# Last feed-forward tile split into two column halves, with its own gating, residual, layernorm and store tail

A Trainium2 kernel in raw Bass for eight cores, reviewed for correctness before it was run.

## The reference

~~~python
import numpy as np
import jax
import jax.numpy as jnp
def _softmax(x, axis=-1):
    return jax.nn.softmax(x, axis=axis)
def _gelu(x):
    return jax.nn.gelu(x, approximate=True)
def _silu(x):
    return jax.nn.silu(x)
def _sigmoid(x):
    return jax.nn.sigmoid(x)
def _layernorm(x, axis=-1, eps=1e-5):
    m = jnp.mean(x, axis=axis, keepdims=True)
    v = jnp.var(x, axis=axis, keepdims=True)
    return (x - m) / jnp.sqrt(v + eps)
def _scatter_add(tgt, idx, src, axis=0):
    return tgt.at[idx].add(src)
def _segment_sum(src, seg, n):
    return jax.ops.segment_sum(src, seg, n)
kernel_name = 'mk_seq_postln_d1_jaxref_1024_752de4'
def setup_inputs(seed: int = 0):
    np.random.seed(seed)
    _w = jnp.asarray
    def _L0_attn_setup():
        import jax, jax.numpy as jnp
        import numpy as np
        D_MODEL = 1024
        B, S = (4, 4096)
        def _linear_scan(x_scan, a):
            def combine(l, r):
                al, xl = l
                ar, xr = r
                return (al * ar, ar * xl + xr)
            _, h = jax.lax.associative_scan(combine, (a, x_scan), axis=1)
            return h
        key = jax.random.key(seed)
        ks = jax.random.split(key, 4)
        scale = 1.0 / np.sqrt(D_MODEL)
        return {'x': jax.random.normal(ks[0], (B, S, D_MODEL), dtype=jnp.float32), 'Wg': jax.random.normal(ks[1], (D_MODEL, D_MODEL), dtype=jnp.float32) * scale, 'bg': jnp.zeros((D_MODEL,), dtype=jnp.float32), 'Wv': jax.random.normal(ks[2], (D_MODEL, D_MODEL), dtype=jnp.float32) * scale, 'bv': jnp.zeros((D_MODEL,), dtype=jnp.float32), 'Wd': jax.random.normal(ks[3], (D_MODEL, D_MODEL), dtype=jnp.float32) * scale, 'bd': jnp.ones((D_MODEL,), dtype=jnp.float32)}
    _L0_attn_in = _L0_attn_setup()
    def _L0_ffn_setup():
        import jax, jax.numpy as jnp
        import numpy as np
        DIM = 1024
        def _reference_tuple_inner(x, W_r, W_k, W_v, mu_r, mu_k):
            B, T, C = x.shape
            x_prev = jnp.concatenate([jnp.zeros((B, 1, C), x.dtype), x[:, :-1, :]], axis=1)
            xr = mu_r * x + (1.0 - mu_r) * x_prev
            xk = mu_k * x + (1.0 - mu_k) * x_prev
            r = jax.nn.sigmoid(jnp.einsum('btc,dc->btd', xr, W_r))
            k = jnp.einsum('btc,dc->btd', xk, W_k)
            k_act = jnp.square(jax.nn.relu(k))
            out = r * jnp.einsum('btc,dc->btd', k_act, W_v)
            new_state = x[:, -1, :]
            return (out, new_state)
        key = jax.random.key(seed)
        ks = jax.random.split(key, 6)
        B, T, C = (8, 2048, DIM)
        x = jax.random.normal(ks[0], (B, T, C), dtype=jnp.float32)
        s = 1.0 / np.sqrt(C)
        W_r = jax.random.uniform(ks[1], (C, C), jnp.float32, -s, s)
        W_k = jax.random.uniform(ks[2], (C, C), jnp.float32, -s, s)
        W_v = jax.random.uniform(ks[3], (C, C), jnp.float32, -s, s)
        mu_r = jax.random.uniform(ks[4], (C,), jnp.float32)
        mu_k = jax.random.uniform(ks[5], (C,), jnp.float32)
        return {'x': x, 'W_r': W_r, 'W_k': W_k, 'W_v': W_v, 'mu_r': mu_r, 'mu_k': mu_k}
    _L0_ffn_in = _L0_ffn_setup()
    _d = {
        "L0_attn_x": _L0_attn_in["x"],
        "L0_attn_Wg": _L0_attn_in["Wg"],
        "L0_attn_bg": _L0_attn_in["bg"],
        "L0_attn_Wv": _L0_attn_in["Wv"],
        "L0_attn_bv": _L0_attn_in["bv"],
        "L0_attn_Wd": _L0_attn_in["Wd"],
        "L0_attn_bd": _L0_attn_in["bd"],
        "L0_ffn_W_r": _L0_ffn_in["W_r"],
        "L0_ffn_W_k": _L0_ffn_in["W_k"],
        "L0_ffn_W_v": _L0_ffn_in["W_v"],
        "L0_ffn_mu_r": _L0_ffn_in["mu_r"],
        "L0_ffn_mu_k": _L0_ffn_in["mu_k"],
    }
    _x0 = _d["L0_attn_x"]
    _d["L0_attn_x"] = jax.random.normal(jax.random.fold_in(jax.random.key(seed), 1), (8, 4096, 1024), dtype=_x0.dtype)
    del _x0
    return _d
def reference(L0_attn_x, L0_attn_Wg, L0_attn_bg, L0_attn_Wv, L0_attn_bv, L0_attn_Wd, L0_attn_bd, L0_ffn_W_r, L0_ffn_W_k, L0_ffn_W_v, L0_ffn_mu_r, L0_ffn_mu_k):
    def _L0_attn_ref(x, Wg, bg, Wv, bv, Wd, bd):
        import jax, jax.numpy as jnp
        import numpy as np
        D_MODEL = 1024
        B, S = (4, 4096)
        def _linear_scan(x_scan, a):
            def combine(l, r):
                al, xl = l
                ar, xr = r
                return (al * ar, ar * xl + xr)
            _, h = jax.lax.associative_scan(combine, (a, x_scan), axis=1)
            return h
        g = jnp.einsum('bsd,de->bse', x, Wg) + bg
        v = jnp.einsum('bsd,de->bse', x, Wv) + bv
        d = jnp.einsum('bsd,de->bse', x, Wd) + bd
        x_scan = jax.nn.sigmoid(g) * jnp.tanh(v)
        a = 0.001 + 0.998 * jax.nn.sigmoid(d)
        return _linear_scan(x_scan, a)
    def _L0_ffn_ref(x, W_r, W_k, W_v, mu_r, mu_k):
        import jax, jax.numpy as jnp
        import numpy as np
        DIM = 1024
        def _reference_tuple_inner(x, W_r, W_k, W_v, mu_r, mu_k):
            B, T, C = x.shape
            x_prev = jnp.concatenate([jnp.zeros((B, 1, C), x.dtype), x[:, :-1, :]], axis=1)
            xr = mu_r * x + (1.0 - mu_r) * x_prev
            xk = mu_k * x + (1.0 - mu_k) * x_prev
            r = jax.nn.sigmoid(jnp.einsum('btc,dc->btd', xr, W_r))
            k = jnp.einsum('btc,dc->btd', xk, W_k)
            k_act = jnp.square(jax.nn.relu(k))
            out = r * jnp.einsum('btc,dc->btd', k_act, W_v)
            new_state = x[:, -1, :]
            return (out, new_state)
        return _reference_tuple_inner(x, W_r, W_k, W_v, mu_r, mu_k)[0]
    x = L0_attn_x
    x = _layernorm(x + _L0_attn_ref(x, L0_attn_Wg, L0_attn_bg, L0_attn_Wv, L0_attn_bv, L0_attn_Wd, L0_attn_bd), axis=-1)
    x = _layernorm(x + _L0_ffn_ref(x, L0_ffn_W_r, L0_ffn_W_k, L0_ffn_W_v, L0_ffn_mu_r, L0_ffn_mu_k), axis=-1)
    return x
~~~

## The kernel before

This version passed the check below.

~~~python
import contextlib
import numpy as np
import concourse.bass as bass
import concourse.mybir as mybir
from concourse.bass_utils import run_bass_kernel_spmd
F32 = mybir.dt.float32
BF16 = mybir.dt.bfloat16
AF = mybir.ActivationFunctionType
ALU = mybir.AluOpType
D = 1024
NB = 8
T = 8
N = 512
SEQ = T * N
EPS = 1e-5
UNITS = [(t, k) for k in range(NB) for t in (0, 1)] + [(t, k) for t in range(2, T) for k in range(NB)]
UIDX = {tk: u for u, tk in enumerate(UNITS)}
NU = len(UNITS)
NSLOT = NU + NB * T
END = NSLOT + 7
STAT_AT = {0: 17, 1: 22, 2: 27}
STAT_AT.update({t: 8 * t + 9 for t in range(3, T)})
STAT_AT.update({T + t: NU + 8 * t + 9 for t in range(T)})
Q_STATS = {s: q for q, s in STAT_AT.items()}
Q_FIRST = {s + 1: q for q, s in STAT_AT.items()}
Q_SECOND = {s + 2: q for q, s in STAT_AT.items()}
Q_THIRD = {s + 3: q for q, s in STAT_AT.items()}
Q_FOURTH = {s + 4: q for q, s in STAT_AT.items()}
SUM_AT = {}
SQ_AT = {}
for t in range(T):
    for k in range(4):
        free = {1: 18, 2: 23}.get(t, 0)
        SUM_AT.setdefault(max(free, UIDX[(t, 4 + k)] + 1), []).append((t, k))
        SQ_AT.setdefault(max(free, UIDX[(t, 2 * k + 1)] + 2), []).append((t, k))
        SUM_AT.setdefault(NU + 8 * t + 8, []).append((T + t, k))
        SQ_AT.setdefault(NU + 8 * t + (7, 8, 9, 9)[k], []).append((T + t, k))
MIX_AT = {}
for k in range(NB):
    MIX_AT.setdefault(NU - 8 + k, []).append((0, k))
for t in range(1, T):
    for k in range(NB):
        MIX_AT.setdefault(NU + 8 * (t - 1) + min(k, 6), []).append((t, k))
ZUSE = {0: (0, 1), 1: (1, 1), 2: (2, 1), 3: (0, 2), 4: (1, 2), 5: (0, 3), 6: (1, 3), 7: (0, 4)}
def build_nc():
    nc = bass.Bass("TRN2", target_bir_lowering=False)
    xt = nc.dram_tensor("xt", [T, 128, NB * N], F32, kind="ExternalInput").ap()
    wg_d = nc.dram_tensor("wg", [128, 8192], F32, kind="ExternalInput").ap()
    wv_d = nc.dram_tensor("wv", [128, 8192], F32, kind="ExternalInput").ap()
    wd_d = nc.dram_tensor("wd", [128, 8192], F32, kind="ExternalInput").ap()
    wr_d = nc.dram_tensor("wr", [128, 8192], F32, kind="ExternalInput").ap()
    wk_d = nc.dram_tensor("wk", [128, 8192], F32, kind="ExternalInput").ap()
    wo_d = nc.dram_tensor("wvf", [128, 8192], F32, kind="ExternalInput").ap()
    bpk_d = nc.dram_tensor("bpk", [128, 40], F32, kind="ExternalInput").ap()
    yt = nc.dram_tensor("yt", [T, 128, NB * N], F32, kind="ExternalOutput").ap()
    y1d = nc.dram_tensor("y1d", [128, NB * SEQ], F32, kind="Internal").ap()
    y1d3 = y1d.rearrange("p (k n) -> p k n", k=NB)
    es = contextlib.ExitStack()
    with es:
        def sb(name, shape, dt, stack=es):
            return stack.enter_context(nc.sbuf_tensor(name, shape, dt))
        wrb = sb("wrb", [128, 8192], BF16)
        wkb = sb("wkb", [128, 8192], BF16)
        wob = sb("wob", [128, 8192], BF16)
        z0 = sb("z0", [128, NB * (N + 1)], F32)
        z1 = sb("z1", [128, NB * (N + 1)], F32)
        xbf = [sb("xbf0", [128, NB * N], BF16), sb("xbf1", [128, NB * N], BF16)]
        xra = sb("xra", [128, NB * N], BF16)
        y1a = sb("y1a", [128, NB * (N + 1)], F32)
        dif = sb("dif", [128, 2 * N], F32)
        zs = sb("zs", [128, 4 * N], BF16)
        zq = sb("zq", [128, NB * N], BF16)
        var = sb("var", [128, N], F32)
        bpk = sb("bpk_s", [128, 40], F32)
        ones = sb("ones", [128, 128], BF16)
        carry = sb("carry", [128, NB], F32)
        eps = sb("eps", [128, 1], F32)
        part_a = contextlib.ExitStack()
        wgb = sb("wgb", [128, 8192], BF16, part_a)
        wvb = sb("wvb", [128, 8192], BF16, part_a)
        wdb = sb("wdb", [128, 8192], BF16, part_a)
        xres = sb("xres", [128, 4 * N], F32, part_a)
        sg = sb("sg", [128, 3 * N], F32, part_a)
        aa = sb("aa", [128, 3 * N], F32, part_a)
        part_a.close()
        rb = [sb("r0", [128, NB * N], F32), sb("r1", [128, NB * N], F32)]
        kab = [sb("kab0", [128, NB * N], BF16), sb("kab1", [128, NB * N], BF16)]
        xrb = sb("xrb", [128, NB * N], BF16)
        rl = sb("rl", [128, 2 * N], F32)
        bank = [es.enter_context(nc.psum_tensor(f"b{i}", [128, N], F32)) for i in range(6)]
        psm = es.enter_context(nc.psum_tensor("psm", [128, N], F32))
        psq = es.enter_context(nc.psum_tensor("psq", [128, N], F32))
        def sem(name):
            return es.enter_context(nc.semaphore(name))
        s_const, s_bpk = sem("const"), sem("bpk_in")
        s_wa = [sem(f"wa{k}") for k in range(NB)]
        s_wr, s_wk, s_wo = sem("wr_in"), sem("wk_in"), sem("wo_in")
        s_xbf = [sem(f"xbf{i}_in") for i in range(3)]
        s_xres = [sem(f"xres{i}_in") for i in range(4)]
        s_st = [[sem(f"z{i}_out{h}") for h in range(2)] for i in range(3)]
        s_y1 = [sem(f"y1_{k}_in") for k in range(NB)]
        s_yo = [[sem(f"y{i}_out{h}") for h in range(2)] for i in range(2)]
        s_trio, s_grp, s_stat = sem("trio"), sem("grp"), sem("stat")
        s_sg, s_tv, s_sd = sem("sg_done"), sem("tv_done"), sem("sd_done")
        s_msq, s_rs, s_zq = sem("msq"), sem("rs"), sem("zq_done")
        s_rl, s_kab, s_r = sem("rl_done"), sem("kab_done"), sem("r_done")
        s_xs, s_scan, s_var, s_sub, s_app = sem("xs"), sem("scan"), sem("var_done"), sem("sub"), sem("app")
        s_dif, s_mix, s_om = sem("dif_done"), sem("mix"), sem("om")
        s_aff, s_car, s_z, s_zs, s_res = sem("aff"), sem("car"), sem("z_add"), sem("zs_done"), sem("res_add")
        block = es.enter_context(nc.Block())
        zx = wkb[:, :].bitcast(F32)
        y1buf = [y1a, z1]
        xk = [xbf[0], xbf[1]]
        xr = [xra, xrb]
        xin = [xbf[0], xbf[1], xra]
        def blk(t, k):
            return t[:, k * N:(k + 1) * N]
        def ring(t, i, n):
            return t[:, (i % n) * N:(i % n + 1) * N]
        def zcols(q, lo, hi):
            if q >= T:
                return rb[(q - T) % 2][:, lo * N:hi * N]
            if ZUSE[q][0] == 2:
                return zx[:, lo * N:hi * N]
            return (z0, z1)[ZUSE[q][0]][:, lo * N:hi * N]
        def z3(q, h):
            return zcols(q, 4 * h, 4 * h + 4).rearrange("p (k n) -> p k n", k=4)
        def y1now(t, k):
            return y1buf[t % 2][:, k * (N + 1) + 1:(k + 1) * (N + 1)]
        def y1prev(t, k):
            return y1buf[t % 2][:, k * (N + 1):k * (N + 1) + N]
        mean4 = bass.AP(psm, 0, [[N, 128], [0, 4], [1, N]])
        rstd4 = bass.AP(psq, 0, [[N, 128], [0, 4], [1, N]])
        def wt(w, k, kc):
            return w[:, (k * 8 + kc) * 128:(k * 8 + kc + 1) * 128]
        @block.sync
        def _(sp):
            sp.dma_start(out=bpk[:, :], in_=bpk_d).then_inc(s_bpk, 16)
            def load_res(u):
                t, k = UNITS[u]
                if u >= 4:
                    sp.wait_ge(s_z, u - 3)
                sp.dma_start(out=ring(xres, u, 4), in_=xt[t][:, k * N:(k + 1) * N]).then_inc(s_xres[u % 4], 16)
            def load_y1(t, k):
                b, n = ZUSE[t]
                sp.wait_ge(s_st[b][k // 4], 16 * n)
                if t == 0:
                    sp.wait_ge(s_const, 4)
                    sp.dma_start(out=y1now(0, k), in_=y1d3[:, k, 0:N]).then_inc(s_y1[k], 16)
                    return
                b, n = ZUSE[t - 1]
                sp.wait_ge(s_st[b][k // 4], 16 * n)
                if t == 1:
                    sp.wait_ge(s_st[1][0], 16 * ZUSE[6][1])
                    sp.wait_ge(s_st[1][1], 16 * ZUSE[6][1])
                else:
                    sp.wait_ge(s_res, 8 * (t - 2) + k + 1)
                sp.dma_start(out=y1buf[t % 2][:, k * (N + 1):(k + 1) * (N + 1)],
                             in_=y1d3[:, k, t * N - 1:(t + 1) * N]).then_inc(s_y1[k], 16)
            def store(q, h):
                sp.wait_ge(s_app, 2 * q + h + 1)
                if q < T:
                    sp.dma_start(out=y1d3[:, 4 * h:4 * h + 4, q * N:(q + 1) * N],
                                 in_=z3(q, h)).then_inc(s_st[ZUSE[q][0]][h], 16)
                else:
                    sp.dma_start(out=yt[q - T][:, 4 * h * N:(4 * h + 4) * N],
                                 in_=zcols(q, 4 * h, 4 * h + 4)).then_inc(s_yo[(q - T) % 2][h], 16)
            for u in range(3):
                load_res(u)
            for s in range(END):
                if s + 3 < NU:
                    load_res(s + 3)
                if s in Q_THIRD:
                    store(Q_THIRD[s], 0)
                if s in Q_FOURTH:
                    store(Q_FOURTH[s], 1)
                if s == 40:
                    for k in range(NB):
                        load_y1(0, k)
                if s == NU - 1:
                    for k in range(NB):
                        load_y1(1, k)
                if s >= NU and (s - NU) // 8 + 1 < T:
                    t, j = (s - NU) // 8 + 1, (s - NU) % 8
                    if t >= 2:
                        for k in ((0, 1, 2), (3, 4), (5, 6, 7))[j] if j < 3 else ():
                            load_y1(t, k)
            for i in range(2):
                for h in range(2):
                    sp.wait_ge(s_yo[i][h], 16 * (T // 2))
        @block.gpsimd
        def _(g):
            g.memset(ones[:, :], 1.0 / D).then_inc(s_const, 1)
            g.memset(carry[:, :], 0.0).then_inc(s_const, 1)
            g.memset(eps[:, :], EPS).then_inc(s_const, 1)
            g.memset(bass.AP(y1a, 0, [[NB * (N + 1), 128], [N + 1, NB]]), 0.0).then_inc(s_const, 1)
            def load_x(t, h):
                if t >= 3:
                    last = UIDX[(t - 3, NB - 1)]
                    g.wait_ge(s_trio, 3 * last + 3)
                g.dma_start(out=xin[t % 3][:, 4 * h * N:(4 * h + 4) * N],
                            in_=xt[t][:, 4 * h * N:(4 * h + 4) * N]).then_inc(s_xbf[t % 3], 16)
            def load_wa(k):
                cols = slice(k * 1024, (k + 1) * 1024)
                g.dma_start(out=wgb[:, cols], in_=wg_d[:, cols]).then_inc(s_wa[k], 16)
                g.dma_start(out=wvb[:, cols], in_=wv_d[:, cols]).then_inc(s_wa[k], 16)
                g.dma_start(out=wdb[:, cols], in_=wd_d[:, cols]).then_inc(s_wa[k], 16)
            load_x(0, 0)
            load_x(0, 1)
            load_wa(0)
            load_x(1, 0)
            load_x(1, 1)
            for k in range(1, NB):
                load_wa(k)
                if k == 4:
                    load_x(2, 0)
                    load_x(2, 1)
            def affine(u):
                g.wait_ge(s_sd, u + 1)
                g.tensor_scalar(out=ring(aa, u, 3), in0=ring(aa, u, 3), scalar1=0.998, scalar2=0.001,
                                op0=ALU.mult, op1=ALU.add).then_inc(s_aff, 1)
            def z_add(u):
                t, k = UNITS[u]
                g.wait_ge(s_scan, u + 1)
                zb = zcols(t, k, k + 1)
                g.tensor_copy(out=carry[:, k:k + 1], in_=zb[:, N - 1:N]).then_inc(s_car, 1)
                g.wait_ge(s_car, u + 1)
                g.wait_ge(s_xres[u % 4], 16 * (u // 4 + 1))
                g.tensor_tensor(out=zb, in0=zb, in1=ring(xres, u, 4), op=ALU.add).then_inc(s_z, 1)
            def pair_sum(q, k):
                if q < T:
                    g.wait_ge(s_z, UIDX[(q, 4 + k)] + 1)
                else:
                    g.wait_ge(s_res, 8 * (q - T) + 4 + k + 1)
                if q >= 1:
                    g.wait_ge(s_stat, q)
                g.tensor_tensor(out=blk(zs, k), in0=zcols(q, k, k + 1), in1=zcols(q, 4 + k, 5 + k),
                                op=ALU.add).then_inc(s_zs, 1)
            def res_add(t, k):
                g.wait_ge(s_om, 8 * t + k + 1)
                zb = blk(rb[t % 2], k)
                g.tensor_tensor(out=zb, in0=zb, in1=y1now(t, k), op=ALU.add).then_inc(s_res, 1)
            for s in range(END):
                if s < NU:
                    affine(s)
                if 1 <= s <= NU:
                    z_add(s - 1)
                if NU < s <= NSLOT:
                    t, j = (s - 1 - NU) // 8, (s - 1 - NU) % 8
                    for i in range(3 * j, 3 * j + 3):
                        if i >= 16:
                            res_add(t, i - 16)
                for q, k in SUM_AT.get(s, ()):
                    pair_sum(q, k)
                if s in (16, 17, 25, 33, 41):
                    t = {16: 3, 17: 4, 25: 5, 33: 6, 41: 7}[s]
                    load_x(t, 0)
                    load_x(t, 1)
                if s == 19:
                    for c in range(4):
                        cols = slice(c * 2048, (c + 1) * 2048)
                        g.dma_start(out=wrb[:, cols], in_=wr_d[:, cols]).then_inc(s_wr, 16)
                if s == 21:
                    for c in range(4):
                        cols = slice(c * 2048, (c + 1) * 2048)
                        g.dma_start(out=wob[:, cols], in_=wo_d[:, cols]).then_inc(s_wo, 16)
                if s == 35:
                    g.wait_ge(s_st[2][0], 16)
                    g.wait_ge(s_st[2][1], 16)
                    for c in range(4):
                        cols = slice(c * 2048, (c + 1) * 2048)
                        g.dma_start(out=wkb[:, cols], in_=wk_d[:, cols]).then_inc(s_wk, 16)
        @block.scalar
        def _(a):
            a.wait_ge(s_bpk, 16)
            a.wait_ge(s_const, 4)
            def evac(u):
                t, k = UNITS[u]
                b = 3 * (u % 2)
                if u >= 3:
                    a.wait_ge(s_scan, u - 2)
                a.wait_ge(s_trio, 3 * u + 1)
                a.activation(out=ring(sg, u, 3), in_=bank[b][:, :], func=AF.Sigmoid,
                             bias=bpk[:, k:k + 1]).then_inc(s_sg, 1)
                a.wait_ge(s_trio, 3 * u + 2)
                a.activation(out=bank[b + 1][:, :], in_=bank[b + 1][:, :], func=AF.Tanh,
                             bias=bpk[:, 8 + k:9 + k]).then_inc(s_tv, 1)
                a.wait_ge(s_trio, 3 * u + 3)
                a.activation(out=ring(aa, u, 3), in_=bank[b + 2][:, :], func=AF.Sigmoid,
                             bias=bpk[:, 16 + k:17 + k]).then_inc(s_sd, 1)
            def square(q, p):
                if q < T:
                    a.wait_ge(s_z, UIDX[(q, 2 * p + 1)] + 1)
                else:
                    a.wait_ge(s_res, 8 * (q - T) + 2 * p + 2)
                if q >= 1:
                    a.wait_ge(s_stat, q)
                a.activation(out=zq[:, 2 * p * N:(2 * p + 2) * N], in_=zcols(q, 2 * p, 2 * p + 2),
                             func=AF.Square).then_inc(s_zq, 1)
            def square_mean(q):
                a.wait_ge(s_stat, q + 1)
                a.activation(out=var[:, :], in_=psm[:, :], func=AF.Square).then_inc(s_msq, 1)
            def rstd(q):
                a.wait_ge(s_var, q + 1)
                a.activation(out=var[:, :], in_=var[:, :], func=AF.Ln, bias=eps[:, 0:1]).then_inc(s_msq, 1)
                a.wait_ge(s_msq, 2 * q + 2)
                a.activation(out=psq[:, :], in_=var[:, :], func=AF.Exp, scale=-0.5).then_inc(s_rs, 1)
            def relu(n):
                t, k = n // 8, n % 8
                gidx = 24 * t + k
                a.wait_ge(s_grp, gidx + 1)
                if n >= 2:
                    a.wait_ge(s_kab, n - 1)
                a.activation(out=ring(rl, n, 2), in_=bank[gidx % 6][:, :], func=AF.Relu).then_inc(s_rl, 1)
            def relu_square(n):
                t, k = n // 8, n % 8
                a.wait_ge(s_rl, n + 1)
                if t >= 2:
                    a.wait_ge(s_grp, 24 * (t - 2) + 24)
                a.activation(out=blk(kab[t % 2], k), in_=ring(rl, n, 2), func=AF.Square).then_inc(s_kab, 1)
            def gate(n):
                t, k = n // 8, n % 8
                gidx = 24 * t + 8 + k
                a.wait_ge(s_grp, gidx + 1)
                if t >= 2:
                    a.wait_ge(s_yo[t % 2][k // 4], 16 * (t // 2))
                a.activation(out=blk(rb[t % 2], k), in_=bank[gidx % 6][:, :], func=AF.Sigmoid).then_inc(s_r, 1)
            for s in range(END):
                if s in Q_FIRST:
                    square_mean(Q_FIRST[s])
                if s < NU:
                    evac(s)
                elif s < NSLOT:
                    t, j = (s - NU) // 8, (s - NU) % 8
                    for i in range(3 * j, 3 * j + 3):
                        if i < 8:
                            relu(8 * t + i)
                            if i >= 1:
                                relu_square(8 * t + i - 1)
                        elif i < 16:
                            if i == 8:
                                relu_square(8 * t + 7)
                            gate(8 * t + i - 8)
                for q, p in SQ_AT.get(s, ()):
                    square(q, p)
                if s in Q_FIRST:
                    rstd(Q_FIRST[s])
        @block.vector
        def _(v):
            v.wait_ge(s_bpk, 16)
            v.wait_ge(s_const, 4)
            def product(u):
                b = 3 * (u % 2)
                v.wait_ge(s_sg, u + 1)
                v.wait_ge(s_tv, u + 1)
                v.tensor_tensor(out=ring(sg, u, 3), in0=ring(sg, u, 3), in1=bank[b + 1][:, :],
                                op=ALU.mult).then_inc(s_xs, 1)
            def scan(u):
                t, k = UNITS[u]
                v.wait_ge(s_aff, u + 1)
                v.wait_ge(s_xs, u + 1)
                if t >= 1:
                    v.wait_ge(s_car, UIDX[(t - 1, k)] + 1)
                b, n = ZUSE[t]
                if n >= 2:
                    v.wait_ge(s_st[b][k // 4], 16 * (n - 1))
                v.tensor_tensor_scan(out=zcols(t, k, k + 1), data0=ring(aa, u, 3), data1=ring(sg, u, 3),
                                     initial=carry[:, k:k + 1], op0=ALU.mult, op1=ALU.add).then_inc(s_scan, 1)
            def variance(q):
                v.wait_ge(s_msq, 2 * q + 1)
                v.tensor_tensor(out=var[:, :], in0=psq[:, :], in1=var[:, :],
                                op=ALU.subtract).then_inc(s_var, 1)
            def centre(q, h):
                v.wait_ge(s_zs, 4 * q + 4)
                v.wait_ge(s_zq, 4 * q + 4)
                v.tensor_tensor(out=z3(q, h), in0=z3(q, h), in1=mean4, op=ALU.subtract).then_inc(s_sub, 1)
            def scale(q, h):
                v.wait_ge(s_rs, q + 1)
                v.wait_ge(s_sub, 2 * q + h + 1)
                v.tensor_tensor(out=z3(q, h), in0=z3(q, h), in1=rstd4, op=ALU.mult).then_inc(s_app, 1)
            def mix(t, k):
                n = 8 * t + k
                v.wait_ge(s_y1[k], 16 * (t + 1))
                v.tensor_tensor(out=ring(dif, n, 2), in0=y1now(t, k), in1=y1prev(t, k),
                                op=ALU.subtract).then_inc(s_dif, 1)
                v.wait_ge(s_dif, n + 1)
                if t < 2:
                    v.wait_ge(s_trio, 3 * UIDX[(6 + t, NB - 1)] + 3)
                else:
                    v.wait_ge(s_grp, 24 * (t - 2) + 8)
                v.scalar_tensor_tensor(out=blk(xk[t % 2], k), in0=ring(dif, n, 2), scalar=bpk[:, 32 + k:33 + k],
                                       in1=y1prev(t, k), op0=ALU.mult, op1=ALU.add).then_inc(s_mix, 1)
                if t == 1:
                    v.wait_ge(s_z, NU)
                elif t >= 2:
                    v.wait_ge(s_grp, 24 * (t - 2) + 16)
                v.scalar_tensor_tensor(out=blk(xr[t % 2], k), in0=ring(dif, n, 2), scalar=bpk[:, 24 + k:25 + k],
                                       in1=y1prev(t, k), op0=ALU.mult, op1=ALU.add).then_inc(s_mix, 1)
            def gated(t, k):
                gidx = 24 * t + 16 + k
                v.wait_ge(s_r, 8 * t + k + 1)
                v.wait_ge(s_grp, gidx + 1)
                zb = blk(rb[t % 2], k)
                v.tensor_tensor(out=zb, in0=zb, in1=bank[gidx % 6][:, :], op=ALU.mult).then_inc(s_om, 1)
            for s in range(END):
                if s in Q_FIRST:
                    variance(Q_FIRST[s])
                if s < NU:
                    product(s)
                    scan(s)
                elif s < NSLOT:
                    t, j = (s - NU) // 8, (s - NU) % 8
                    for i in range(3 * j, 3 * j + 3):
                        if i >= 16:
                            gated(t, i - 16)
                if s in Q_FIRST:
                    centre(Q_FIRST[s], 0)
                if s in Q_SECOND:
                    centre(Q_SECOND[s], 1)
                if s in Q_THIRD:
                    scale(Q_THIRD[s], 0)
                if s in Q_FOURTH:
                    scale(Q_FOURTH[s], 1)
                for t, k in MIX_AT.get(s, ()):
                    mix(t, k)
        @block.tensor
        def _(p):
            p.wait_ge(s_const, 4)
            def trio(u):
                t, k = UNITS[u]
                b = 3 * (u % 2)
                p.wait_ge(s_wa[k], 48)
                p.wait_ge(s_xbf[t % 3], 32 * (t // 3 + 1))
                for gi, (w, freed) in enumerate(((wgb, s_sg), (wvb, s_xs), (wdb, s_sd))):
                    if u >= 2:
                        p.wait_ge(freed, u - 1)
                    for kc in range(NB):
                        mm = p.matmul(out=bank[b + gi][:, :], lhsT=wt(w, k, kc), rhs=blk(xin[t % 3], kc),
                                      start=(kc == 0), stop=(kc == NB - 1))
                    mm.then_inc(s_trio, 1)
            def group(t, i):
                gidx = 24 * t + i
                kind, k = i // 8, i % 8
                old = gidx - 6
                if old < 0:
                    u = NU - 2 + gidx // 3
                    p.wait_ge((s_sg, s_xs, s_sd)[gidx % 3], u + 1)
                else:
                    p.wait_ge((s_rl, s_r, s_om)[old % 24 // 8], 8 * (old // 24) + old % 8 + 1)
                w = (wkb, wrb, wob)[kind]
                rhs = (xk[t % 2], xr[t % 2], kab[t % 2])[kind]
                if t == 0 and k == 0:
                    p.wait_ge((s_wk, s_wr, s_wo)[kind], 64)
                for kc in range(NB):
                    if kind == 0 and k == 0:
                        p.wait_ge(s_mix, 16 * t + 2 * kc + 1)
                    if kind == 1 and k == 0:
                        p.wait_ge(s_mix, 16 * t + 2 * kc + 2)
                    if kind == 2 and k == 0:
                        p.wait_ge(s_kab, 8 * t + kc + 1)
                    mm = p.matmul(out=bank[gidx % 6][:, :], lhsT=wt(w, k, kc), rhs=blk(rhs, kc),
                                  start=(kc == 0), stop=(kc == NB - 1))
                mm.then_inc(s_grp, 1)
            def stats(q):
                if q >= 1:
                    p.wait_ge(s_app, 2 * q)
                for k in range(4):
                    p.wait_ge(s_zs, 4 * q + k + 1)
                    p.matmul(out=psm[:, :], lhsT=ones[:, :], rhs=blk(zs, k), start=(k == 0), stop=(k == 3))
                for k in range(NB):
                    p.wait_ge(s_zq, 4 * q + k // 2 + 1)
                    mm = p.matmul(out=psq[:, :], lhsT=ones[:, :], rhs=blk(zq, k), start=(k == 0), stop=(k == NB - 1))
                mm.then_inc(s_stat, 1)
            for s in range(END):
                if s < NU:
                    trio(s)
                elif s < NSLOT:
                    t, j = (s - NU) // 8, (s - NU) % 8
                    for i in range(3 * j, 3 * j + 3):
                        group(t, i)
                if s in Q_STATS:
                    stats(Q_STATS[s])
    return nc
def slab_lin(w):
    return np.ascontiguousarray(
        np.asarray(w, np.float32).reshape(8, 128, 8, 128)
        .transpose(1, 2, 0, 3).reshape(128, 8192))
def kernel(L0_attn_x, L0_attn_Wg, L0_attn_bg, L0_attn_Wv, L0_attn_bv, L0_attn_Wd,
           L0_attn_bd, L0_ffn_W_r, L0_ffn_W_k, L0_ffn_W_v, L0_ffn_mu_r, L0_ffn_mu_k):
    x = np.asarray(L0_attn_x, dtype=np.float32)
    B = x.shape[0]
    packs = [np.asarray(a, np.float32).reshape(NB, 128).T
             for a in (L0_attn_bg, L0_attn_bv, L0_attn_bd, L0_ffn_mu_r, L0_ffn_mu_k)]
    bpk = np.ascontiguousarray(np.concatenate(packs, axis=1))
    shared = {
        "wg": slab_lin(L0_attn_Wg),
        "wv": slab_lin(L0_attn_Wv),
        "wd": slab_lin(L0_attn_Wd),
        "wr": slab_lin(np.asarray(L0_ffn_W_r, np.float32).T),
        "wk": slab_lin(np.asarray(L0_ffn_W_k, np.float32).T),
        "wvf": slab_lin(np.asarray(L0_ffn_W_v, np.float32).T),
        "bpk": bpk,
    }
    nc = build_nc()
    in_maps = []
    for b in range(B):
        m = dict(shared)
        m["xt"] = np.ascontiguousarray(
            x[b].reshape(T, N, NB, 128).transpose(0, 3, 2, 1)).reshape(T, 128, NB * N)
        in_maps.append(m)
    res = run_bass_kernel_spmd(nc, in_maps, core_ids=list(range(B)))
    out = np.empty((B, SEQ, D), dtype=np.float32)
    for b in range(B):
        out[b] = np.asarray(res.results[b]["yt"]).reshape(T, 128, NB, N).transpose(0, 3, 2, 1).reshape(SEQ, D)
    return out
~~~

## The change

The final tile used to run its output matmuls, gating, residual add, statistics and normalisation over all 512 columns, so its normalisation started only after its last output matmul. The change splits those steps for tile 7 into two 256-column halves, so the first half's layernorm and store overlap the second half's matmuls. The first half keeps `psm` and `psq` for its statistics, and the second takes two of the rotating PSUM banks once they are free. Vector takes over a few of the last residual and pair-sum operations from GpSimd to shorten the end of the chain.

~~~diff
--- before.py
+++ after.py
@@ -16,12 +16,14 @@
 UNITS = [(t, k) for k in range(NB) for t in (0, 1)] + [(t, k) for t in range(2, T) for k in range(NB)]
 UIDX = {tk: u for u, tk in enumerate(UNITS)}
 NU = len(UNITS)
 NSLOT = NU + NB * T
-END = NSLOT + 7
+END = NSLOT
+LAST = T - 1
+H = N // 2
 STAT_AT = {0: 17, 1: 22, 2: 27}
 STAT_AT.update({t: 8 * t + 9 for t in range(3, T)})
-STAT_AT.update({T + t: NU + 8 * t + 9 for t in range(T)})
+STAT_AT.update({T + t: NU + 8 * t + 9 for t in range(T - 1)})
 Q_STATS = {s: q for q, s in STAT_AT.items()}
 Q_FIRST = {s + 1: q for q, s in STAT_AT.items()}
 Q_SECOND = {s + 2: q for q, s in STAT_AT.items()}
 Q_THIRD = {s + 3: q for q, s in STAT_AT.items()}
@@ -32,10 +34,11 @@
     for k in range(4):
         free = {1: 18, 2: 23}.get(t, 0)
         SUM_AT.setdefault(max(free, UIDX[(t, 4 + k)] + 1), []).append((t, k))
         SQ_AT.setdefault(max(free, UIDX[(t, 2 * k + 1)] + 2), []).append((t, k))
-        SUM_AT.setdefault(NU + 8 * t + 8, []).append((T + t, k))
-        SQ_AT.setdefault(NU + 8 * t + (7, 8, 9, 9)[k], []).append((T + t, k))
+        if t < LAST:
+            SUM_AT.setdefault(NU + 8 * t + 8, []).append((T + t, k))
+            SQ_AT.setdefault(NU + 8 * t + (7, 8, 9, 9)[k], []).append((T + t, k))
 MIX_AT = {}
 for k in range(NB):
     MIX_AT.setdefault(NU - 8 + k, []).append((0, k))
 for t in range(1, T):
@@ -106,8 +109,11 @@
         s_rl, s_kab, s_r = sem("rl_done"), sem("kab_done"), sem("r_done")
         s_xs, s_scan, s_var, s_sub, s_app = sem("xs"), sem("scan"), sem("var_done"), sem("sub"), sem("app")
         s_dif, s_mix, s_om = sem("dif_done"), sem("mix"), sem("om")
         s_aff, s_car, s_z, s_zs, s_res = sem("aff"), sem("car"), sem("z_add"), sem("zs_done"), sem("res_add")
+        s_rend, s_zsv, s_end_st, s_end_sq = sem("res_end"), sem("zs_end"), sem("end_stat"), sem("end_msq")
+        s_end_var, s_end_ln, s_end_rs = sem("end_var"), sem("end_ln"), sem("end_rs")
+        s_end_sub, s_end_app, s_end_out = sem("end_sub"), sem("end_app"), sem("end_out")
         block = es.enter_context(nc.Block())
         zx = wkb[:, :].bitcast(F32)
         y1buf = [y1a, z1]
         xk = [xbf[0], xbf[1]]
@@ -126,10 +132,25 @@
         def z3(q, h):
             return zcols(q, 4 * h, 4 * h + 4).rearrange("p (k n) -> p k n", k=4)
         def y1now(t, k):
             return y1buf[t % 2][:, k * (N + 1) + 1:(k + 1) * (N + 1)]
+        def half1(k, h):
+            first = k * (N + 1) + 1 + h * H
+            return y1buf[LAST % 2][:, first:first + H]
         def y1prev(t, k):
             return y1buf[t % 2][:, k * (N + 1):k * (N + 1) + N]
+        rend = rb[LAST % 2]
+        endv = var
+        pm = (psm, bank[(24 * LAST + 32) % 6])
+        pq = (psq, bank[(24 * LAST + 33) % 6])
+        def cols(h):
+            return slice(h * H, (h + 1) * H)
+        def half(t, k, h):
+            return t[:, k * N + h * H:k * N + (h + 1) * H]
+        def halves(t, k, n, h):
+            return t[:, k * N:(k + n) * N].rearrange("p (k n) -> p k n", k=n)[:, :, h * H:(h + 1) * H]
+        def over4(t):
+            return bass.AP(t, 0, [[N, 128], [0, 4], [1, H]])
         mean4 = bass.AP(psm, 0, [[N, 128], [0, 4], [1, N]])
         rstd4 = bass.AP(psq, 0, [[N, 128], [0, 4], [1, N]])
         def wt(w, k, kc):
             return w[:, (k * 8 + kc) * 128:(k * 8 + kc + 1) * 128]
@@ -184,11 +205,18 @@
                     t, j = (s - NU) // 8 + 1, (s - NU) % 8
                     if t >= 2:
                         for k in ((0, 1, 2), (3, 4), (5, 6, 7))[j] if j < 3 else ():
                             load_y1(t, k)
+            yl = yt[LAST].rearrange("p (k n) -> p k n", k=NB)
+            for h in range(2):
+                for j in range(2):
+                    sp.wait_ge(s_end_app, 2 * h + j + 1)
+                    sp.dma_start(out=yl[:, 4 * j:4 * j + 4, cols(h)],
+                                 in_=halves(rend, 4 * j, 4, h)).then_inc(s_end_out, 16)
             for i in range(2):
                 for h in range(2):
-                    sp.wait_ge(s_yo[i][h], 16 * (T // 2))
+                    sp.wait_ge(s_yo[i][h], 16 * (T // 2 - i))
+            sp.wait_ge(s_end_out, 64)
         @block.gpsimd
         def _(g):
             g.memset(ones[:, :], 1.0 / D).then_inc(s_const, 1)
             g.memset(carry[:, :], 0.0).then_inc(s_const, 1)
@@ -247,9 +275,9 @@
                     z_add(s - 1)
                 if NU < s <= NSLOT:
                     t, j = (s - 1 - NU) // 8, (s - 1 - NU) % 8
                     for i in range(3 * j, 3 * j + 3):
-                        if i >= 16:
+                        if i >= 16 and t < LAST:
                             res_add(t, i - 16)
                 for q, k in SUM_AT.get(s, ()):
                     pair_sum(q, k)
                 if s in (16, 17, 25, 33, 41):
@@ -269,8 +297,24 @@
                     g.wait_ge(s_st[2][1], 16)
                     for c in range(4):
                         cols = slice(c * 2048, (c + 1) * 2048)
                         g.dma_start(out=wkb[:, cols], in_=wk_d[:, cols]).then_inc(s_wk, 16)
+            def res_half(j):
+                h, k = j // 8, j % 8
+                g.wait_ge(s_om, 8 * LAST + j + 1)
+                zb = half(rend, k, h)
+                g.tensor_tensor(out=zb, in0=zb, in1=half1(k, h), op=ALU.add).then_inc(s_res, 1)
+            def pair_half(h, k):
+                g.wait_ge(s_res, 8 * LAST + 8 * h + 4 + k + 1)
+                if k == 0 and h == 0:
+                    g.wait_ge(s_stat, 2 * T - 1)
+                g.tensor_tensor(out=half(zs, k, h), in0=half(rend, k, h), in1=half(rend, 4 + k, h),
+                                op=ALU.add).then_inc(s_zs, 1)
+            for h in range(2):
+                for k in range(NB - h):
+                    res_half(8 * h + k)
+                    if k >= 4 and (h == 0 or k < 6):
+                        pair_half(h, k - 4)
         @block.scalar
         def _(a):
             a.wait_ge(s_bpk, 16)
             a.wait_ge(s_const, 4)
@@ -344,8 +388,30 @@
                 for q, p in SQ_AT.get(s, ()):
                     square(q, p)
                 if s in Q_FIRST:
                     rstd(Q_FIRST[s])
+            def square_half(h, k, n, added, count):
+                a.wait_ge(added, count)
+                if h == 0 and k == 0:
+                    a.wait_ge(s_stat, 2 * T - 1)
+                a.activation(out=halves(zq, k, n, h), in_=halves(rend, k, n, h), func=AF.Square).then_inc(s_zq, 1)
+            def statistics(h):
+                a.wait_ge(s_end_st, h + 1)
+                a.activation(out=endv[:, cols(h)], in_=pm[h][:, 0:H], func=AF.Square).then_inc(s_end_sq, 1)
+                a.wait_ge(s_end_var, h + 1)
+                a.activation(out=endv[:, cols(h)], in_=endv[:, cols(h)], func=AF.Ln,
+                             bias=eps[:, 0:1]).then_inc(s_end_ln, 1)
+                a.wait_ge(s_end_ln, h + 1)
+                a.activation(out=pq[h][:, 0:H], in_=endv[:, cols(h)], func=AF.Exp,
+                             scale=-0.5).then_inc(s_end_rs, 1)
+            for k in range(0, NB, 2):
+                square_half(0, k, 2, s_res, 8 * LAST + k + 2)
+            statistics(0)
+            for k in range(0, 6, 2):
+                square_half(1, k, 2, s_res, 8 * LAST + 8 + k + 2)
+            square_half(1, 6, 1, s_res, 8 * LAST + 8 + 7)
+            square_half(1, 7, 1, s_rend, 1)
+            statistics(1)
         @block.vector
         def _(v):
             v.wait_ge(s_bpk, 16)
             v.wait_ge(s_const, 4)
@@ -410,9 +476,9 @@
                     scan(s)
                 elif s < NSLOT:
                     t, j = (s - NU) // 8, (s - NU) % 8
                     for i in range(3 * j, 3 * j + 3):
-                        if i >= 16:
+                        if i >= 16 and t < LAST:
                             gated(t, i - 16)
                 if s in Q_FIRST:
                     centre(Q_FIRST[s], 0)
                 if s in Q_SECOND:
@@ -422,8 +488,53 @@
                 if s in Q_FOURTH:
                     scale(Q_FOURTH[s], 1)
                 for t, k in MIX_AT.get(s, ()):
                     mix(t, k)
+            def gated_half(j):
+                h, k = j // 8, j % 8
+                v.wait_ge(s_r, 8 * LAST + k + 1)
+                v.wait_ge(s_grp, 24 * LAST + 16 + j + 1)
+                zb = half(rend, k, h)
+                v.tensor_tensor(out=zb, in0=zb, in1=bank[(24 * LAST + 16 + j) % 6][:, 0:H],
+                                op=ALU.mult).then_inc(s_om, 1)
+            def variance_half(h):
+                v.wait_ge(s_end_sq, h + 1)
+                v.tensor_tensor(out=endv[:, cols(h)], in0=pq[h][:, 0:H], in1=endv[:, cols(h)],
+                                op=ALU.subtract).then_inc(s_end_var, 1)
+            def centre_half(h, j):
+                zb = halves(rend, 4 * j, 4, h)
+                v.tensor_tensor(out=zb, in0=zb, in1=over4(pm[h]), op=ALU.subtract).then_inc(s_end_sub, 1)
+            def scale_half(h, j):
+                v.wait_ge(s_end_rs, h + 1)
+                v.wait_ge(s_end_sub, 2 * h + j + 1)
+                zb = halves(rend, 4 * j, 4, h)
+                v.tensor_tensor(out=zb, in0=zb, in1=over4(pq[h]), op=ALU.mult).then_inc(s_end_app, 1)
+            for j in range(11):
+                gated_half(j)
+            variance_half(0)
+            gated_half(11)
+            centre_half(0, 0)
+            gated_half(12)
+            centre_half(0, 1)
+            gated_half(13)
+            scale_half(0, 0)
+            gated_half(14)
+            gated_half(15)
+            v.wait_ge(s_om, 8 * LAST + 16)
+            v.tensor_tensor(out=half(rend, 7, 1), in0=half(rend, 7, 1), in1=half1(7, 1),
+                            op=ALU.add).then_inc(s_rend, 1)
+            v.wait_ge(s_res, 8 * LAST + 15)
+            v.tensor_tensor(out=half(zs, 2, 1), in0=half(rend, 2, 1), in1=half(rend, 6, 1),
+                            op=ALU.add).then_inc(s_zsv, 1)
+            v.wait_ge(s_rend, 1)
+            v.tensor_tensor(out=half(zs, 3, 1), in0=half(rend, 3, 1), in1=half(rend, 7, 1),
+                            op=ALU.add).then_inc(s_zsv, 1)
+            scale_half(0, 1)
+            variance_half(1)
+            centre_half(1, 0)
+            centre_half(1, 1)
+            scale_half(1, 0)
+            scale_half(1, 1)
         @block.tensor
         def _(p):
             p.wait_ge(s_const, 4)
             def trio(u):
@@ -476,11 +587,48 @@
                     trio(s)
                 elif s < NSLOT:
                     t, j = (s - NU) // 8, (s - NU) % 8
                     for i in range(3 * j, 3 * j + 3):
-                        group(t, i)
+                        if i < 16 or t < LAST:
+                            group(t, i)
                 if s in Q_STATS:
                     stats(Q_STATS[s])
+            def out_half(j):
+                h, k = j // 8, j % 8
+                gidx = 24 * LAST + 16 + j
+                if j < 6:
+                    p.wait_ge(s_r, 8 * LAST + j + 3)
+                else:
+                    p.wait_ge(s_om, 8 * LAST + j - 5)
+                for kc in range(NB):
+                    if j == 0:
+                        p.wait_ge(s_kab, 8 * LAST + kc + 1)
+                    mm = p.matmul(out=bank[gidx % 6][:, 0:H], lhsT=wt(wob, k, kc), rhs=half(kab[LAST % 2], kc, h),
+                                  start=(kc == 0), stop=(kc == NB - 1))
+                mm.then_inc(s_grp, 1)
+            def stat_half(h):
+                if h == 0:
+                    p.wait_ge(s_app, 2 * (2 * T - 1))
+                else:
+                    p.wait_ge(s_om, 8 * LAST + 12)
+                for k in range(4):
+                    if h == 1 and k >= 2:
+                        p.wait_ge(s_zsv, k - 1)
+                    else:
+                        p.wait_ge(s_zs, 4 * (2 * T - 1) + 4 * h + k + 1)
+                    p.matmul(out=pm[h][:, 0:H], lhsT=ones[:, :], rhs=half(zs, k, h), start=(k == 0), stop=(k == 3))
+                for k in range(NB):
+                    first = 4 * (2 * T - 1) + 4 * h
+                    p.wait_ge(s_zq, first + (k // 2 + 1 if (h == 0 or k < 6) else k - 2))
+                    mm = p.matmul(out=pq[h][:, 0:H], lhsT=ones[:, :], rhs=half(zq, k, h),
+                                  start=(k == 0), stop=(k == NB - 1))
+                mm.then_inc(s_end_st, 1)
+            for j in range(11):
+                out_half(j)
+            stat_half(0)
+            for j in range(11, 16):
+                out_half(j)
+            stat_half(1)
     return nc
 def slab_lin(w):
     return np.ascontiguousarray(
         np.asarray(w, np.float32).reshape(8, 128, 8, 128)
~~~

## The check

The check is the build for the chip, then a run in the instruction-level simulator with its race detector on. The run must end, and the outputs must be finite and agree with the reference within bounds. The ways it can end:

A. it passes
B. a data race: two accesses to the same memory (SBUF, PSUM or DRAM) that nothing orders, a PSUM bank conflict among them
C. a semaphore race: a wait that different increments can meet, or an increment or clear that is not ordered with a wait and can change what the wait sees
D. deadlock or hang: instructions wait on each other for ever, whether the build finds the cycle, the simulator stops, or the run times out
E. NaN or inf turns up in an output or on the way
F. wrong values: finite, but they differ from the reference by more than the check allows
G. a read of memory that was never written or still holds another tile's data, or an access out of bounds
H. the build refuses the kernel: no space, an operand or instruction that the hardware rules do not allow, or a check of the builder such as low-precision accumulation
I. the chip stops the program with an error

## The review, before the run

**Schedule cut.** `END = NSLOT` stops the loops at s = 127. The last looped statistic is q = 14, at slot 121, and its last stage is at 125. Its sums are at 120 and its squares at 119 to 121, so nothing is lost. `res_add(6, k)` ends at s = 120. `s_yo[1]` now gets three stores, and `16 * (T // 2 - i)` asks for 48. `gate` at t = 7 also asks for 48.

**PSUM rotation.** `out_half(j)` uses bank (184 + j) % 6.
- For j < 6 the earlier user is gate k = j + 2, and the wait is `8 * LAST + j + 3`, which is exact.
- For j ≥ 6 the earlier user is gated half j − 6, and `8 * LAST + j - 5` is exact.
- `pm[1]` is bank 200 % 6 = 2 and `pq[1]` is bank 3. Their last readers are gated halves 10 and 11. `p.wait_ge(s_om, 8 * LAST + 12)` covers both.
- Gated halves 12 to 15 read banks 4, 5, 0 and 1, so they never meet `stat_half(1)`.
- `psm` and `psq` are free at `s_app` ≥ 30, after both `scale(14, ·)`.

**Counts.**
- `s_grp`: 168 + 16 + 16 = 200. `gated_half` waits 185 + j.
- `s_om`: 56 + 16 = 72.
- `s_res`: 56 + 8 + 7 = 71. The sixteenth add is on Vector under `s_rend`.
- `s_zs`: 60 + 4 + 2 = 66. `stat_half(1)` waits 65 and 66, then `s_zsv` 1 and 2.
- `s_zq`: 60 + 4 + 5 = 69. For h = 1, `first` is 64; k = 6 waits 68 and k = 7 waits 69.
- `s_end_sub` and `s_end_app` reach 4 in the order awaited. `s_end_out` is awaited only at its total of 64.

Each compute semaphore has one incrementing engine; `s_zsv` and `s_rend` keep Vector off GpSimd's counters.

**In-place `rend`.** `centre_half` has no wait of its own. It follows `variance_half(h)`, which waits `s_end_sq`. Scalar raised that after `s_end_st`, and PE raised `s_end_st` only after waiting for every pair sum and square of that half. All readers of the uncentred data are therefore ordered transitively. The old kernel already relied on such chains: `res_add` reads y1 through `s_om` alone.

**`var`, `zs`, `zq` reuse.** `statistics(0)` overwrites `var` after `stat_half(0)`, which waited on `scale(14)` and hence on the previous Exp. The first new GpSimd and Scalar writers of `zs` and `zq` wait `s_stat` ≥ 15. Vector's writes to `zs` inherit that through `s_res` ≥ 71.

**PSUM engine overlap.** Scalar's Square of `pm[h]` completes before Vector's variance and centre. Exp writes `pq[h]` after `s_end_var`. Centre reads `pm[h]`, a different bank.

**Progress.** Vector stops at `variance_half(0)` after gated half 10. PE needs only `s_om` ≥ 61 to reach `stat_half(0)`, and GpSimd needs ≥ 64 to finish the first half, so that wait is met. PE then issues halves 11 to 15 with waits up to 66. `scale_half(0, 0)` needs the Exp, whose only Vector dependency is already issued. `s_res` ≥ 71 needs gated half 14, which is earlier in program order. No cycle found.

**Same-engine hazards.** The Vector residual waits `s_om` ≥ 72, the pair sums wait `s_res` and `s_rend`, and scale waits `s_end_sub`. Ln to Exp waits `s_end_ln`.

**Shapes and names.** `halves` gives [128, n, 256]. `over4` gives [128, 4, 256] with one PSUM input. `half1` ends at 4104, the width of `z1`. GpSimd's local `cols = slice(...)` shadows the new helper, but no GpSimd code calls the helper. No SBUF is added. Ten more semaphores make about 73 of the 256 on the core, of which some are reserved.

**Numerics.** The formula and dtypes are unchanged. Every half column of `rend`, `zs`, `zq` and the statistics banks is written before it is read.

**Least trust.** The interleaved halves of `rend` deserve it: Vector, Scalar, GpSimd and DMA touch alternate 256-column strips unordered. The strips are disjoint in bytes, so only a detector using bounding ranges would object. The old kernel already had unordered, interleaved strided stores into `y1d` and passed.

Chances: A 92, B 3, C 1, D 1, E 0.5, F 1, G 0.5, H 1, I 0.

Forecast: A

## The result

The version passed the check. It also gave the right result on a Trainium2 chip.

## An earlier try

An earlier version of this change failed with a data race:

~~~text
PsumBankConflict: PSUM bank conflict (core 0): PE WRITE(psm) and the earlier DVE READ(psm) both use PSUM bank 6, partitions 0-31, and nothing orders them: the earlier instruction is DVE instruction #467 and engine PE is only synchronized with DVE instructions through #466. Two engines may not access one 2048-byte PSUM bank within the same 32-partition quadrant at the same time, reads included and whether or not their bytes overlap (here partitions 0-127 on DVE and 0-127 on PE): the bank is one single-ported RAM per partition and the hardware does not arbitrate. On trn2 the NEFF runs to completion and NRT reports TRAINIUM_NC_ERROR_TYPE_PSUM_COLLISION (NRT_EXEC_COMPLETED_WITH_ERR, code 1004), a colliding read can return corrupted data and a colliding Activation or DVE write is mostly dropped; measured for every pairing of a PE write, an Activation read or write and a DVE read or write in one block, clean across quadrants and across banks. Order the two with a semaphore wait, or put them on different banks. (neuron-cc's scheduler fences such pairs, in a pass concourse does not run; Tile serializes the accesses to each PSUM bank.)
[cut]
~~~

From that version to this one:

~~~diff
--- before.py
+++ after.py
@@ -140,14 +140,16 @@
             return y1buf[t % 2][:, k * (N + 1):k * (N + 1) + N]
         rend = rb[LAST % 2]
         endv = var
+        pm = (psm, bank[(24 * LAST + 32) % 6])
+        pq = (psq, bank[(24 * LAST + 33) % 6])
         def cols(h):
             return slice(h * H, (h + 1) * H)
         def half(t, k, h):
             return t[:, k * N + h * H:k * N + (h + 1) * H]
         def halves(t, k, n, h):
             return t[:, k * N:(k + n) * N].rearrange("p (k n) -> p k n", k=n)[:, :, h * H:(h + 1) * H]
-        def over4(t, h):
-            return bass.AP(t, h * H, [[N, 128], [0, 4], [1, H]])
+        def over4(t):
+            return bass.AP(t, 0, [[N, 128], [0, 4], [1, H]])
         mean4 = bass.AP(psm, 0, [[N, 128], [0, 4], [1, N]])
         rstd4 = bass.AP(psq, 0, [[N, 128], [0, 4], [1, N]])
         def wt(w, k, kc):
@@ -394,12 +396,12 @@
                 a.activation(out=halves(zq, k, n, h), in_=halves(rend, k, n, h), func=AF.Square).then_inc(s_zq, 1)
             def statistics(h):
                 a.wait_ge(s_end_st, h + 1)
-                a.activation(out=endv[:, cols(h)], in_=psm[:, cols(h)], func=AF.Square).then_inc(s_end_sq, 1)
+                a.activation(out=endv[:, cols(h)], in_=pm[h][:, 0:H], func=AF.Square).then_inc(s_end_sq, 1)
                 a.wait_ge(s_end_var, h + 1)
                 a.activation(out=endv[:, cols(h)], in_=endv[:, cols(h)], func=AF.Ln,
                              bias=eps[:, 0:1]).then_inc(s_end_ln, 1)
                 a.wait_ge(s_end_ln, h + 1)
-                a.activation(out=psq[:, cols(h)], in_=endv[:, cols(h)], func=AF.Exp,
+                a.activation(out=pq[h][:, 0:H], in_=endv[:, cols(h)], func=AF.Exp,
                              scale=-0.5).then_inc(s_end_rs, 1)
             for k in range(0, NB, 2):
                 square_half(0, k, 2, s_res, 8 * LAST + k + 2)
@@ -496,16 +498,16 @@
                                 op=ALU.mult).then_inc(s_om, 1)
             def variance_half(h):
                 v.wait_ge(s_end_sq, h + 1)
-                v.tensor_tensor(out=endv[:, cols(h)], in0=psq[:, cols(h)], in1=endv[:, cols(h)],
+                v.tensor_tensor(out=endv[:, cols(h)], in0=pq[h][:, 0:H], in1=endv[:, cols(h)],
                                 op=ALU.subtract).then_inc(s_end_var, 1)
             def centre_half(h, j):
                 zb = halves(rend, 4 * j, 4, h)
-                v.tensor_tensor(out=zb, in0=zb, in1=over4(psm, h), op=ALU.subtract).then_inc(s_end_sub, 1)
+                v.tensor_tensor(out=zb, in0=zb, in1=over4(pm[h]), op=ALU.subtract).then_inc(s_end_sub, 1)
             def scale_half(h, j):
                 v.wait_ge(s_end_rs, h + 1)
                 v.wait_ge(s_end_sub, 2 * h + j + 1)
                 zb = halves(rend, 4 * j, 4, h)
-                v.tensor_tensor(out=zb, in0=zb, in1=over4(psq, h), op=ALU.mult).then_inc(s_end_app, 1)
+                v.tensor_tensor(out=zb, in0=zb, in1=over4(pq[h]), op=ALU.mult).then_inc(s_end_app, 1)
             for j in range(11):
                 gated_half(j)
             variance_half(0)
@@ -606,16 +608,18 @@
             def stat_half(h):
                 if h == 0:
                     p.wait_ge(s_app, 2 * (2 * T - 1))
+                else:
+                    p.wait_ge(s_om, 8 * LAST + 12)
                 for k in range(4):
                     if h == 1 and k >= 2:
                         p.wait_ge(s_zsv, k - 1)
                     else:
                         p.wait_ge(s_zs, 4 * (2 * T - 1) + 4 * h + k + 1)
-                    p.matmul(out=psm[:, cols(h)], lhsT=ones[:, :], rhs=half(zs, k, h), start=(k == 0), stop=(k == 3))
+                    p.matmul(out=pm[h][:, 0:H], lhsT=ones[:, :], rhs=half(zs, k, h), start=(k == 0), stop=(k == 3))
                 for k in range(NB):
                     first = 4 * (2 * T - 1) + 4 * h
                     p.wait_ge(s_zq, first + (k // 2 + 1 if (h == 0 or k < 6) else k - 2))
-                    mm = p.matmul(out=psq[:, cols(h)], lhsT=ones[:, :], rhs=half(zq, k, h),
+                    mm = p.matmul(out=pq[h][:, 0:H], lhsT=ones[:, :], rhs=half(zq, k, h),
                                   start=(k == 0), stop=(k == NB - 1))
                 mm.then_inc(s_end_st, 1)
             for j in range(11):
~~~

## Which parts matter

Each of these was run through the same check:

- the change without its part at lines 348 to 414 (from `@block.vector`) of the kernel before: failed with a data race ("RaceCondition: Single-core race (core 0) / READ(r1) without proper synchronization with prior op WRITE(r1) which is Pool instruction #369, but this READ is only synchronized with Pool instructions through #368. / Prior Instruction I-1307 :  PL TensorTensor out=[dt.float32@r1_set:[[4096, 128], [1, 256]]] in=[dt.float32@r1_set:[[4096, 128], [1, 256]], dt.float32@z1_set+1:[[4104, 128], [1, 256]]] op=AluOpType.add  update:S[res_add]++1")
- the change without its part at lines 426 to 483 (from `@block.tensor`) of the kernel before: deadlocked ("DeadlockException: Deadlock detected! / simulate(): machine quiescent with 5 timeline(s) still parked — deadlock: /   core 0 I-1306: parked on SemWait { wait: SyncWait { sync_type: semaphore, id: 157, ant_name: Some("om"), wait_mode: sem_ge_imm, wait_value: Some(57), wait_reg: None }, receive_overhead_ns: 8 }")

## Why

**Statistics banks.** The earlier try put both halves in `psm` and `psq`, at different columns. PE's first write in `stat_half(1)` waits `s_zs` ≥ 65. That is `pair_half(1, 0)`, which waits `s_res` ≥ 69. `res_half(12)` supplies that count after `s_om` ≥ 69, the increment of `gated_half(12)`.

Vector's next instruction is `centre_half(0, 1)`, which still reads `psm`. The message fits this exactly: PE is synchronized through #466, and #467 is the reader. Counting Vector's compute instructions from one puts `gated_half(12)` at 466 and `centre_half(0, 1)` at 467. Disjoint columns did not help, because the rule goes by bank and quadrant, as "PSUM — Partial Sum Buffer" in the Trainium skill states.

The second half now uses `bank[(24 * LAST + 32) % 6]` and `bank[(24 * LAST + 33) % 6]`, banks 2 and 3. Their last readers are `gated_half(10)` and `gated_half(11)`, and `p.wait_ge(s_om, 8 * LAST + 12)` waits for both. The `s_zs` ≥ 65 chain already implies `s_om` ≥ 69, so that wait is probably redundant; leaving it out was not run.

The move settles `psq` as well. `scale_half(0, 1)` comes after both `s_zsv` increments in Vector's order, so nothing in the earlier try held PE's second `psq` group behind it. The shown error stopped at `psm`, so a conflict there was not run. Adding waits in place of new banks would have had to hold the `psm` group of `stat_half(1)` behind `centre_half(0, 1)` and its `psq` group behind `scale_half(0, 1)`.

**Ownership of tile 7 in `r1`.** Each half strip is multiplied by Vector, added to by GpSimd (the last one by Vector), squared by Scalar, then centred. `gated_half` carries no wait on GpSimd. That is safe because it is the first operation on its strip after Scalar's sigmoid.

The first run with a part left out drops Scalar's tail and the guard `if i >= 16 and t < LAST:` in Vector's loop. Vector's loop then also runs `gated(7, k)`, which raises `s_om` to 57 and releases `res_half(0)`. The later `gated_half(0)` reads the same strip with no wait on that add. The reported writer matches `res_half(0)`: `r1` and `z1` at offset 1, 256 columns, `res_add`. The printed line does not name the reader; `gated_half(0)` is an inference.

The centring writes also have no wait of their own. They follow `variance_half(h)`, which waits `s_end_sq`. Scalar raised that after `s_end_st`, and PE raised `s_end_st` only after waiting for every pair sum and square of the half.

**Matching tails.** The second left-out run drops Vector's tail and PE's tail and guard. In code order, GpSimd leaves its slot loop and `res_half(0)` is its first wait, `s_om` ≥ 57. The holder should be `gated_half(0)`, the first operation after Vector's loop. That operation is absent, and the loop's guard skips `gated` for tile 7, so count 57 never comes. The printed wait, `om` at 57, fits this one: its I-1306 comes directly before I-1307, the add of `res_half(0)` that the other run prints. PE's unguarded loop would also wait for 57, in `group(7, 22)`.

**Split counters.** The last residual add and two pair sums moved to Vector under `s_rend` and `s_zsv`. GpSimd therefore stays the only incrementer of `s_res`, which ends at 71, and of `s_zs`, which ends at 66. Sharing `s_res` would let a wait be met by the wrong engine's increment; that was not run.

**Not settled.** The runs do not test each new wait alone, nor how much time the change saves.

## On a chip

A simulator pass leaves open how the table-based Ln and Exp behind the reciprocal standard deviation come out on silicon; "ScalarE: Activation LUTs" in the Trainium skill measures exp off by up to 165 ULP, and nothing shown says how the simulator evaluates it. For this version the chip run closed the question, since it gave the right result.

## The review in hindsight

The forecast was right. The deciding step was the PSUM rotation: it worked out `pm[1]` as "bank 200 % 6 = 2 and `pq[1]` is bank 3", named gated halves 10 and 11 as the last readers, and checked the wait on `s_om`. This is the area where the earlier try failed. The progress paragraph also followed the waits on `s_om` between Vector, PE and GpSimd; the second left-out run shows one wait on that counter parked when Vector's and PE's tails are gone.

One real weakness is the choice of the least trusted place. The review gave it to the interleaved strips of `rend`, on the ground that a detector might use bounding ranges, and the detector raised nothing there. The more delicate point was PE starting the second half's statistics while Vector still reads `psm` and `psq` for the first. The review lists "a different bank" for Exp against centre, but never says that PE's `stat_half(1)` can overlap `centre_half(0, 1)` and `scale_half(0, 1)`, and relies on the halves having separate banks.

## What to carry to other kernels

When a serial tail is split into halves that overlap, give each half its own PSUM bank or order the engines by bank; disjoint columns of one bank still conflict within a 32-partition quadrant. For the next writer of a bank, follow its waits back to the exact instruction they reach on each engine that uses the bank, and look for any later instruction there that still touches it. When work moves from a loop into a special tail, check that the loop's guard and the tail agree on every engine: here dropping Vector's guard together with Scalar's tail gave a race, and dropping the tails of Vector and PE together with PE's guard gave a deadlock.
